# A change to a kernel

A Trainium2 kernel in raw Bass. Each change is traced through the code before it is run; then its result is given, and at the end why.

## The inputs

From the reference program:

~~~python
kernel_name = 'mk_xattn_ffn_d2_seqx_r4_f005d8'
~~~

The reference program's inputs, by name, type and shape:

~~~text
x: float32 [4, 512, 512]
ctx_1024: float32 [4, 512, 256]
L0_xattn_Wq: float32 [512, 2048]
L0_xattn_Wk: float32 [256, 2048]
L0_xattn_Wv: float32 [256, 2048]
L0_xattn_Wo: float32 [2048, 512]
L0_xattn_gq: float32 [128]
L0_xattn_gk: float32 [128]
L0_ffn_SU_ug: float32 [512]
L0_ffn_SU_dp: float32 [2048]
L0_ffn_Wscale_ug: float32 [4096]
L0_ffn_Wscale_dp: float32 [512]
L0_ffn_W_up: float32 [2048, 512]
L0_ffn_W_gate: float32 [2048, 512]
L0_ffn_W_down: float32 [512, 2048]
L1_xattn_in_proj_w: float32 [512, 256]
L1_xattn_conv_w: float32 [512, 4]
L1_xattn_conv_b: float32 [512]
L1_xattn_x_proj_w: float32 [48, 512]
L1_xattn_dt_proj_w: float32 [512, 16]
L1_xattn_dt_proj_b: float32 [512]
L1_xattn_A_log: float32 [512, 16]
L1_xattn_D: float32 [512]
L1_ffn_Wr: float32 [16, 512]
L1_ffn_bias: float32 [16]
L1_ffn_Wg: float32 [16, 512, 256]
L1_ffn_Wu: float32 [16, 512, 256]
L1_ffn_Wd: float32 [16, 256, 512]
L1_ffn_sWg: float32 [512, 256]
L1_ffn_sWu: float32 [512, 256]
L1_ffn_sWd: float32 [256, 512]
~~~

## The kernel

This version passes the check below. Parts that the changes do not touch are left out, as marked.

~~~python
from contextlib import ExitStack
import concourse.bass as bass
from concourse import mybir
F32 = mybir.dt.float32
F32R = mybir.dt.float32r
ALU = mybir.AluOpType
ACT = mybir.ActivationFunctionType
AX_X = mybir.AxisListType.X
P = 128
B = 4
S = 512
TB = S // P
DIM = 512
KD = DIM // P
CD = 256
KC = CD // P
# ... lines 17 to 19 left out
    def __init__(self, eng, sem, base=0):
        self.eng, self.sem, self.base, self.n = eng, sem, base, 0
# ... lines 22 to 39 left out
    def sb(self, name, shape, dt=F32):
        return self.stack.enter_context(self.nc.sbuf_tensor(f"{self.stage}_{name}", shape, dt))
# ... lines 42 to 46 left out
    def ps(self, name, shape, dt=F32):
        return self.stack.enter_context(self.nc.psum_tensor(f"{self.stage}_{name}", shape, dt))
    def sem(self, name):
        self.sems.append(self.nc.alloc_semaphore(f"{self.stage}_{name}"))
        return self.sems[-1]
# ... lines 52 to 56 left out
def split_product(pe, out, lhs, rhs, start, stop):
    (lh, ll), (rh, rl) = lhs, rhs
    pe.matmul(out, lh, rh, start=start, stop=False)
    pe.matmul(out, lh, rl, start=False, stop=False)
    return pe.matmul(out, ll, rh, start=False, stop=stop)
# ... lines 62 to 70 left out
        last = dve.tensor_tensor(out, out, work, ALU.mult)
        own.after(last)
def stage_norm(nc, stage, xs, xT, ident, x=None, ctx=None, ctxT=None, rowsout=None):
    with Scope(nc, stage) as m:
        ident_sb = m.sb("ident", [P, P])
# ... lines 76 to 85 left out
        s_ident = m.sem("ident_in")
# ... lines 87 to 195 left out
def stage_attention(nc, xs, xT, ctxT, Wq, Wk, Wv, Wo, gq, gk, W_gate, W_up, guT, ident):
    D = P
    HP = 2
# ... lines 199 to 202 left out
    scale = D ** -0.5
# ... lines 204 to 210 left out
    with Scope(nc, "att") as m:
        ident_sb = m.sb("ident", [P, P])
# ... lines 213 to 240 left out
        bias = m.sb("bias", [P, TB * HP])
# ... lines 242 to 247 left out
        s_const = m.sem("const_in")
# ... lines 249 to 281 left out
        with m.block() as block:
# ... lines 283 to 325 left out
            def _(pe):
# ... lines 327 to 350 left out
                def turn_k(h, bank):
                    for t in range(TB):
                        tr = pe.transpose(ps_w[bank][:, t * P:(t + 1) * P], kn[:, t, h, :], ident_sb[:, :])
                    tr.then_inc(s_kt, 1)
                def sums_q():
                    for n in range(HP * TB):
                        h, t = divmod(n, TB)
                        mm = pe.matmul(ps_o[:, n:n + 1], qsq[:, h, t * P:(t + 1) * P], ones[:, :], start=True, stop=True)
                    mm.then_inc(s_ss, 1)
                def turn_p(i, b, h, k):
# ... lines 361 to 364 left out
                    for t in range(TB):
                        tr = pe.transpose(ps_pt[(b + n) % 2][:, t, :], probs[:, h * TB + t, k * P:(k + 1) * P], ident_sb[:, :])
                    tr.then_inc(s_pt, 1)
                def turn_ffn(hp, i, b):
                    pe.wait_ge(s_fraw, 16 * (i + 1))
                    pe.wait_ge(s_ptlo, TURNS * i + TB + 1)
                    for k in range(KD):
                        tr = pe.transpose(ps_pt[(b + TB) % 2][:, k, :], fraw[:, k * P:(k + 1) * P], ident_sb[:, :])
                    tr.then_inc(s_pt, 1)
                def pv(i, h):
                    pe.wait_ge(s_ptlo, TURNS * i + (TB + 1) * h + TB + 2)
                    d = slice(h * D, (h + 1) * D)
                    for k in range(TB):
                        mm = split_product(pe, ps_o[:, :], (v[:, 0, k, d], v[:, 1, k, d]),
                                           (pT[:, 0, k, :], pT[:, 1, k, :]), k == 0, k == TB - 1)
                    mm.then_inc(s_pv, 1)
                def project(hp, t, bank):
                    rows = slice(t * P, (t + 1) * P)
                    for h in range(HP):
                        mm = split_product(pe, ps_w[bank][:, :], (oT[:, 0, h, rows], oT[:, 1, h, rows]),
                                           (wo[:, hp % 2, 0, h, :], wo[:, hp % 2, 1, h, :]), h == 0, h == HP - 1)
                    mm.then_inc(s_y, 1)
                pe.wait_ge(s_const, 48)
# ... lines 388 to 408 left out
                def iteration(hp, b, last):
# ... lines 410 to 434 left out
                    turn_p(i, b, 0, 2)
                    turn_p(i, b, 0, 3)
# ... lines 437 to 442 stand in the diff
                    if not last:
                        pe.wait_ge(s_kn, j + 1)
# ... lines 445 to 451 stand in the diff
                        pe.wait_ge(s_qlo, 2 * j + 2)
                        kv(cx, "v", 0, 0, s_v)
# ... lines 454 to 480 left out
            def _(act):
                def copy_k(j, half):
                    act.wait_ge(s_k, 2 * j + half + 1)
                    act.copy(kn[:, 2 * half:2 * half + 2, :, :], ps_w[half][:, :]).then_inc(s_kc, 1)
                def q_parts(j, h):
                    bank = ps_w[(2, 0)[h]]
                    act.wait_ge(s_q, 2 * j + h + 1)
                    act.copy(qT[:, 0, h, :], bank[:, :]).then_inc(s_qhi, 1)
                    act.activation(qsq[:, h, :], bank[:, :], ACT.Square).then_inc(s_qsq, 1)
                def kt_hi(j, h):
                    act.wait_ge(s_kt, 2 * j + h + 1)
                    act.activation(kT[:, 0, h, :], ps_w[1 + h][:, :], ACT.Copy, scale=gain[:, 0:1]).then_inc(s_kthi, 1)
                def v_hi(j, half):
                    act.wait_ge(s_v, 2 * j + half + 1)
                    act.copy(v[:, 0, 2 * half:2 * half + 2, :], ps_w[half][:, :]).then_inc(s_vhi, 1)
                def exp(i, n):
                    act.wait_ge(s_max, 8 * i + n + 1)
                    act.activation(probs[:, n, :], ps_s[n % 2][:, :], ACT.Exp, bias=bias[:, n:n + 1],
                                   scale=rq[:, n:n + 1], accum_out=sums[:, n:n + 1]).then_inc(s_exp, 1)
                def pt_hi(i, b, h, k):
                    n = (TB + 1) * h + k
                    act.wait_ge(s_pt, TURNS * i + n + 1)
                    act.copy(pT[:, 0, k, :], ps_pt[(b + n) % 2][:, :, :]).then_inc(s_pthi, 1)
                def ffn_hi(hp, i, b):
                    act.wait_ge(s_pt, TURNS * i + TB + 1)
                    act.wait_ge(s_fst, 16 * (i + 1))
                    act.copy(fT[:, 0, :, :], ps_pt[(b + TB) % 2][:, :, :]).then_inc(s_fhi, 1)
                def o_hi(i, h):
                    act.wait_ge(s_pv, 2 * i + h + 1)
                    act.copy(oT[:, 0, h, :], ps_o[:, :]).then_inc(s_ohi, 1)
# ... lines 511 to 523 left out
                def iteration(hp, b, last):
# ... lines 525 to 539 left out
                    if not last:
                        q_parts(j, 0)
# ... lines 542 to 552 stand in the diff
                    if not last:
                        v_hi(j, 0)
# ... lines 555 to 560 left out
            def _(pool):
# ... lines 562 to 568 left out
                def newton(own, out, value, guess, work):
                    cur = guess
                    for _ in range(NEWTON):
# ... lines 572 to 575 left out
                        own.mark(pool.tensor_scalar(work, work, -0.5, 1.5, ALU.mult, ALU.add))
# ... lines 577 to 617 left out
            def _(dve):
                def split_w(own, hp, cols):
                    dve.wait_ge(s_raw, 48 * (hp + 1))
                    own.after(dve.tensor_copy(w[:, 0, cols], raw[:, cols]))
                    dve.tensor_tensor(w[:, 1, cols], raw[:, cols], w[:, 0, cols].bitcast(F32),
                                      ALU.subtract).then_inc(s_w, 1)
                KV, Q = slice(NQ, NQ + 2 * NKV), slice(0, NQ)
                def split_wo(own, hp):
                    dve.wait_ge(s_rawo, 16 * (hp + 1))
                    own.after(dve.tensor_copy(wo[:, hp % 2, 0, :, :], raw_o[:, :, :]))
                    dve.tensor_tensor(wo[:, hp % 2, 1, :, :], raw_o[:, :, :], wo[:, hp % 2, 0, :, :].bitcast(F32),
                                      ALU.subtract).then_inc(s_wo, 1)
                def row_max(own, i, n):
                    dve.wait_ge(s_s, 8 * i + n + 1)
                    own.after(dve.tensor_reduce(nmax[:, n:n + 1], ps_s[n % 2][:, :], AX_X, ALU.max, negate=True))
                    dve.tensor_tensor(bias[:, n:n + 1], nmax[:, n:n + 1], rq[:, n:n + 1], ALU.mult).then_inc(s_max, 1)
# ... lines 634 to 655 left out
                def kt_lo(j, h):
                    dve.wait_ge(s_kthi, 2 * j + h + 1)
                    dve.scalar_tensor_tensor(kT[:, 1, h, :], ps_w[1 + h][:, :], gain[:, 0:1],
                                             kT[:, 0, h, :].bitcast(F32), ALU.mult, ALU.subtract).then_inc(s_ktlo, 1)
                def v_lo(j, half):
                    dve.wait_ge(s_vhi, 2 * j + half + 1)
                    rows = slice(2 * half, 2 * half + 2)
                    dve.tensor_tensor(v[:, 1, rows, :], ps_w[half][:, :].rearrange("p (a n) -> p a n", a=2),
                                      v[:, 0, rows, :].bitcast(F32), ALU.subtract).then_inc(s_vlo, 1)
                def sum_q(own, j):
                    dve.wait_ge(s_ss, j + 1)
                    ins = dve.tensor_scalar(qss[:, :], ps_o[:, 0:TB * HP], 1.0 / D, RMS_EPS, ALU.mult, ALU.add)
# ... lines 668 to 670 left out
                def pt_lo(i, b, h, k):
                    dve.wait_ge(s_pthi, 8 * i + 4 * h + k + 1)
                    dve.tensor_tensor(pT[:, 1, k, :], ps_pt[(b + (TB + 1) * h + k) % 2][:, :, :].rearrange("p t n -> p (t n)"),
                                      pT[:, 0, k, :].bitcast(F32), ALU.subtract).then_inc(s_ptlo, 1)
                def ffn_lo(i, b):
                    dve.wait_ge(s_fhi, i + 1)
                    dve.tensor_tensor(fT[:, 1, :, :], ps_pt[(b + TB) % 2][:, :, :], fT[:, 0, :, :].bitcast(F32),
                                      ALU.subtract).then_inc(s_ptlo, 1)
                def o_lo(i, h):
                    dve.wait_ge(s_ohi, 2 * i + h + 1)
                    dve.tensor_tensor(oT[:, 1, h, :], ps_o[:, :], oT[:, 0, h, :].bitcast(F32),
                                      ALU.subtract).then_inc(s_olo, 1)
                def add_y(i, b, t):
                    dve.wait_ge(s_y, 4 * i + t + 1)
                    row = xs[:, b * TB + t, :]
                    dve.tensor_tensor(row, ps_w[(2, 0, 1, 2)[t]][:, :], row, ALU.add).then_inc(s_yadd, 1)
# ... lines 687 to 692 left out
                dve.wait_ge(s_const, 48)
                dve.scalar_tensor_tensor(gain[:, :], gains[:, 0:1], scale, gains[:, 1:2], ALU.mult,
# ... lines 695 to 713 left out
                def iteration(own, hp, b, last):
# ... lines 715 to 737 left out
                        q_lo(j, 0)
                    row_recip(i, 7)
# ... lines 740 to 750 stand in the diff
                    if not last:
                        sum_q(own, j)
# ... lines 753 to 778 left out
STATES = 16
RANK = 16
ET = DIM // P
def stage_prep(nc, xs, uT0, hs, wdT, W_down, Wscale_dp, SU, ctxT, in_proj, conv_w, conv_b, x_proj, dt_proj, dt_bias,
               u_d, delta_d, du_d, bc_d, ident, had):
    INTER = W_down.shape[1]
    NB = INTER // P
    AG = NB // KD
    LEVELS = NB.bit_length() - 1
    assert LEVELS % 2 == 0
    NX = RANK + 2 * STATES
    TAPS = conv_w.shape[1]
    SC = DIM ** -0.5
    with Scope(nc, "prep") as m:
        ident_sb = m.sb("ident", [P, P])
        had_f = m.sb("had_f", [P, P])
        had_r = m.sb("had", [P, P], F32R)
# ... lines 796 to 804 stand in the diff
        dt_raw = m.sb("dt_raw", [P, ET, RANK])
        inT = m.sb("inT", [P, 2, KC, DIM], F32R)
        xT = m.sb("xT", [P, ET, NX])
        dtT = m.sb("dtT", [RANK, DIM])
        taps = m.sb("taps", [P, ET, TAPS])
# ... lines 810 to 816 stand in the diff
        soft = m.sb("soft", [P, ET, S])
        relu = [m.sb(f"relu{i}", [P, ET, S]) for i in range(2)]
        du = m.sb("du", [P, ET, S])
# ... lines 820 to 823 left out
        newton = m.sb("newton", [P, TB])
        rstd = m.sb("rstd", [P, TB])
# ... lines 826 to 839 stand in the diff
        s_t, s_te, s_tl = m.sem("turned"), m.sem("turned_out"), m.sem("turned_lo")
        s_cx = [m.sem(f"cx_in{i}") for i in range(2)]
        s_x, s_conv, s_u, s_dve = m.sem("x"), m.sem("conv"), m.sem("u"), m.sem("dve_steps")
        s_d, s_dbl = m.sem("dbl_made"), m.sem("dbl_copied")
        s_z, s_mag, s_relu = m.sem("z"), m.sem("mag_done"), m.sem("relu_done")
        s_ex, s_soft, s_delta, s_du = m.sem("exp_done"), m.sem("ln_done"), m.sem("delta_done"), m.sem("du_done")
        s_st = [m.sem(f"stored_{n}") for n in ("bc", "delta", "du")]
        s_ust = [m.sem(f"stored_u{i}") for i in range(2)]
        s_rs, s_nrm, s_tr, s_nT = m.sem("rstd_done"), m.sem("normed"), m.sem("transposed"), m.sem("transposed_out")
        s_rot, s_rhi, s_rlo = m.sem("rotated"), m.sem("rotated_hi"), m.sem("rotated_lo")
        with m.block() as block:
# ... lines 851 to 859 stand in the diff
                    sp.dma_start(cx[b % 2][:, :, :, :].bitcast(F32), ctxT[b]).then_inc(s_cx[b % 2], 16)
                def store_u(b):
                    sp.wait_ge(s_u, ET * (b + 1))
                    sp.dma_start(u_d[b], us[b % 2][:, :, :]).then_inc(s_ust[b % 2], 16)
                def store_bc(b):
                    sp.wait_ge(s_dbl, b + 1)
                    sp.dma_start(bc_d[b], dbl[RANK:NX, :]).then_inc(s_st[0], 16)
                def store_delta(b):
                    sp.wait_ge(s_delta, b + 1)
                    sp.dma_start(delta_d[b], relu[b % 2][:, :, :]).then_inc(s_st[1], 16)
                    sp.wait_ge(s_du, b + 1)
                    sp.dma_start(du_d[b], du[:, :, :]).then_inc(s_st[2], 16)
# ... lines 872 to 903 stand in the diff
                store_bc(2)
                store_down(3)
                store_u(3)
                store_delta(2)
                store_bc(3)
                store_delta(3)
                for q in s_st:
                    sp.wait_ge(q, 16 * B)
                for i in range(2):
                    sp.wait_ge(s_ust[i], 16 * B // 2)
                sp.wait_ge(s_wst, 16 * KD)
            @block.tensor
            def _(pe):
                def turn_down(n):
                    k, g = divmod(n, AG)
                    if g == 0:
                        pe.wait_ge(s_ws, k + 1)
                    if n >= 2:
# ... lines 922 to 944 stand in the diff
                    pe.wait_ge(s_u, ET * (b + 1))
                    if b:
                        pe.wait_ge(s_dbl, b)
                    for t in range(ET):
                        mm = pe.matmul(ps_d[0:NX, :], xT[:, t, :], us[b % 2][:, t, :], start=(t == 0), stop=(t == ET - 1))
                    mm.then_inc(s_d, 1)
                def step_size(b, t):
                    n = b * ET + t
                    if t == 0:
# ... lines 954 to 959 stand in the diff
                    pe.wait_ge(s_nrm, t + 1)
                    if t >= 2:
                        pe.wait_ge(s_nT, t - 1)
                    for k in range(KD):
                        tr = pe.transpose(turned[t % 2][:, k * P:(k + 1) * P], normed[t % 2][:, k * P:(k + 1) * P], ident_sb[:, :])
                    tr.then_inc(s_tr, 1)
                def rotate(o):
                    if o == 0:
                        pe.wait_ge(s_hs, 2 * KD)
                    if o < 2:
                        pe.wait_ge(s_nT, TB)
                    else:
                        pe.wait_ge(s_rlo, o - 1)
                    for k in range(KD):
# ... lines 974 to 1046 stand in the diff
                        act.wait_ge(s_st[0], 16 * b)
                        act.wait_ge(s_z, ET * b)
                    act.copy(dbl[:, :], ps_d[0:NX, :]).then_inc(s_dbl, 1)
                def parts(b, t):
                    n = b * ET + t
                    act.wait_ge(s_z, n + 1)
                    if b and t == 0:
                        act.wait_ge(s_soft, b)
                    act.activation(mag[:, t, :], ps_z[n % 2][:, :], ACT.Abs, bias=db[:, t:t + 1]).then_inc(s_mag, 1)
                    if b >= 2 and t == 0:
                        act.wait_ge(s_st[1], 16 * (b - 1))
                        act.wait_ge(s_du, b - 1)
                    act.activation(relu[b % 2][:, t, :], ps_z[n % 2][:, :], ACT.Relu, bias=db[:, t:t + 1]).then_inc(s_relu, 1)
                def softplus(b):
                    act.wait_ge(s_mag, ET * (b + 1))
                    act.activation(mag[:, :, :], mag[:, :, :], ACT.Exp, scale=-1.0).then_inc(s_ex, 1)
# ... lines 1063 to 1069 stand in the diff
                    if t >= 2:
                        act.wait_ge(s_tr, t - 1)
                    act.activation(normed[t % 2][:, :], xs[:, t, :], ACT.Identity, bias=shift[:, t:t + 1],
                                   scale=rstd[:, t:t + 1]).then_inc(s_nrm, 1)
# ... lines 1074 to 1130 stand in the diff
                        for two, op in ((0, ALU.add), (1, ALU.subtract)):
                            pool.tensor_tensor(d_v[:, :, two, :], s_v[:, :, 0, :], s_v[:, :, 1, :], op).then_inc(s_bf, 1)
            @block.vector
            def _(dve):
# ... lines 1135 to 1148 stand in the diff
                        ins = dve.scalar_tensor_tensor(c[:, j:S], x[:, 0:S - j], taps[:, t, i:i + 1], c[:, j:S], ALU.mult, ALU.add)
                        if j < TAPS - 1:
# ... lines 1151 to 1164 stand in the diff
                    own.wait()
                    for t in range(TB):
                        own.mark(dve.bn_aggr(meanvar[:, t, :], stats[:, t, :]))
                    own.wait()
                    own.after(dve.tensor_scalar(var_eps[:, :], meanvar[:, :, 1], LN_EPS, None, ALU.add))
                    newton_rsqrt(dve, own, rstd[:, :], var_eps[:, :], guess[:, :], newton[:, :])
                    dve.scalar_tensor_tensor(shift[:, :], meanvar[:, :, 0], -1.0, rstd[:, :], ALU.mult,
                                             ALU.mult).then_inc(s_rs, 1)
                def rotated_lo(o):
# ... lines 1174 to 1205 stand in the diff
    INTER = SU_dp.shape[0]
    BLOCKS = INTER // P
    ALL = B * BLOCKS
    CHUNK = 4
    UNITS = BLOCKS * ET
    GU, ROWS, RING, BANKS = 3, 3, 4, 2
    DELTAS, DUS = 6, 8
    LAG = CHUNK - 1
    SC = DIM ** -0.5
    assert BLOCKS == STATES
    def unit(q):
        p, k = divmod(q, UNITS)
# ... lines 1218 to 1222 left out
    with Scope(nc, "mix") as m:
        ident_sb = m.sb("ident", [P, P])
# ... lines 1225 to 1237 left out
        work = [m.sb(f"work{i}", [P, DIM]) for i in range(2)]
# ... lines 1239 to 1241 left out
        wd = [m.sb(f"wd{i}", [P, CHUNK, DIM]) for i in range(2)]
        sil = [m.sb(f"sil{i}", [P, S]) for i in range(2)]
        hT = [m.sb(f"hT{i}", [P, CHUNK, S]) for i in range(2)]
        delta = [m.sb(f"delta{i}", [P, S]) for i in range(DELTAS)]
        du = [m.sb(f"du{i}", [P, S]) for i in range(DUS)]
# ... lines 1247 to 1249 left out
        ps_g = [m.ps(f"gate{i}", [P, S]) for i in range(2)]
        ps_u = m.ps("up", [P, S])
        ps_y = m.ps("down", [P, DIM])
        state = [m.ps(f"state{i}", [P, S]) for i in range(BANKS)]
        spare = [m.ps(f"spare{i}", [P, DIM]) for i in range(2)]
        s_const = m.sem("const_in")
# ... lines 1256 to 1260 left out
        s_delta = [m.sem(f"delta_in{i}") for i in range(DELTAS)]
        s_du = [m.sem(f"du_in{i}") for i in range(DUS)]
        s_u = [m.sem(f"u_in{i}") for i in range(2)]
# ... lines 1264 to 1269 left out
        s_rot, s_rhi, s_rlo = m.sem("rotated"), m.sem("rotated_hi"), m.sem("rotated_lo")
        s_skip, s_yd = m.sem("skipped"), m.sem("skip_added")
        s_z, s_gat, s_gt, s_res = m.sem("z_done"), m.sem("gated"), m.sem("gated_turned"), m.sem("res_done")
        with m.block() as block:
            @block.sync
            def _(sp):
# ... lines 1276 to 1283 left out
                def load_rows(g):
                    b, n = divmod(g, STATES)
# ... lines 1286 to 1384 left out
                def turn(b, t):
                    pe.wait_ge(s_nrm, TB * (b - 1) + t + 1)
                    if t >= 2:
                        pe.wait_ge(s_nT, TB * (b - 1) + t - 1)
                    elif b >= 2:
                        pe.wait_ge(s_rlo, KD * (b - 1))
                        if b >= 3:
                            pe.wait_ge(s_res, TB * (b - 2))
                    for k in range(KD):
                        tr = pe.transpose(spare[t % 2][:, k * P:(k + 1) * P], work[t % 2][:, k * P:(k + 1) * P], ident_sb[:, :])
                    tr.then_inc(s_tr, 1)
                def rotate(b, o):
                    if o < 2:
                        pe.wait_ge(s_nT, TB * b)
                    else:
                        pe.wait_ge(s_rlo, KD * (b - 1) + o - 1)
                    for k in range(KD):
                        g = 0 if hadamard_sign(k, o) > 0 else 1
                        mm = pe.matmul(spare[o % 2][:, :], hs[:, g, k, :], normT[:, k, :], start=(k == 0), stop=(k == KD - 1))
                    mm.then_inc(s_rot, 1)
# ... lines 1405 to 1476 left out
                def norm(b, t):
                    if t == 0:
                        act.wait_ge(s_rs, b)
                    if t >= 2:
                        act.wait_ge(s_tr, TB * (b - 1) + t - 1)
                    elif b >= 2:
                        act.wait_ge(s_yd, ET * (b - 2) + t + 3)
                    act.activation(work[t % 2][:, :], xs[:, b * TB + t, :], ACT.Identity, bias=shift[:, t:t + 1],
                                   scale=rstd[:, t:t + 1]).then_inc(s_nrm, 1)
# ... lines 1486 to 1491 left out
                def rotated(b, o):
                    act.wait_ge(s_rot, KD * (b - 1) + o + 1)
                    if b >= 2:
                        act.wait_ge(s_up, BLOCKS * (b - 1))
                    act.activation(uT[b % 2][:, 0, o, :], spare[o % 2][:, :], ACT.Copy, scale=SC).then_inc(s_rhi, 1)
# ... lines 1497 to 1669 left out
                def rotated_lo(b, o):
                    dve.wait_ge(s_rhi, KD * (b - 1) + o + 1)
                    dve.scalar_tensor_tensor(uT[b % 2][:, 1, o, :], spare[o % 2][:, :], SC,
                                             uT[b % 2][:, 0, o, :].bitcast(F32), ALU.mult, ALU.subtract).then_inc(s_rlo, 1)
# ... lines 1674 to 1741 left out
def stage_shared_router(nc, xs, x, xT, gate_w, up_w, down_w, Wr, bias, ident, iota, before, token, plan):
    N = B * TB
# ... lines 1744 to 1752 left out
        ident_sb = m.sb("ident", [P, P])
        iota_sb = m.sb("iota", [P, P])
        before_sb = m.sb("before", [P, P])
        ones = m.sb("ones", [P, P])
        token_sb = m.sb("token", [P, N])
        bias_sb = m.sb("bias", [P, EXPERTS])
# ... lines 1759 to 1792 left out
        pair = m.ps("pair", [P, 2, N, EXPERTS])
# ... lines 1794 to 1800 left out
        s_in = m.sem("in")
        s_t, s_whi, s_wlo, s_l = m.sem("turned"), m.sem("w_hi"), m.sem("w_lo"), m.sem("logits_done")
        s_st = m.sem("stored")
# ... lines 1804 to 1808 left out
        s_g, s_u, s_silu, s_lift = m.sem("gate_made"), m.sem("up_made"), m.sem("silu_done"), m.sem("up_copied")
# ... lines 1810 to 2036 left out
        ident_sb = m.sb("ident", [P, P])
# ... lines 2038 to 2042 left out
        xT = [m.sb(f"xT{i}", [P, 2, KD, P], F32R) for i in range(2)]
# ... lines 2044 to 2046 left out
        ps_x = [m.ps(f"x{i}", [P, KD, P]) for i in range(2)]
# ... lines 2048 to 2062 left out
        s_st = m.sem("stored")
# ... lines 2064 to 2237 left out
        s_first, s_sum, s_st = m.sem("first_added"), m.sem("summed"), m.sem("stored")
# ... lines 2239 to 2280 left out
    u_d, delta_d, du_d = (scratch(n, (B, P, ET, S)) for n in ("u_d", "delta_d", "du_d"))
# ... lines 2282 to 2331 left out
~~~

## The check

Each version is built for the chip and then run in the instruction-level simulator with its race detector on. The run must end, and the outputs must be finite and agree with the reference within bounds. A version can fail by a data race, a semaphore race, a deadlock, NaN or inf, wrong values, a read of memory that it has not written, or a refusal by the build. The simulator fills memory that was never written with NaN and refuses most reads of bytes that still belong to an earlier tile.

## Change 1, to the kernel above

~~~diff
--- before.py
+++ after.py
@@ -437,6 +437,7 @@
                     if not last:
                         pe.wait_ge(s_kc, 2 * j + 1)
                         queries(1, 0)
+                    turn_ffn(hp, i, b)
                     pe.wait_ge(s_vlo, 2 * i + 2)
                     pe.wait_ge(s_olo, 2 * i + 2)
                     pv(i, 0)
@@ -445,7 +446,6 @@
                         turn_k(0, 1)
                         pe.wait_ge(s_qlo, 2 * j + 1)
                         turn_k(1, 2)
-                    turn_ffn(hp, i, b)
                     turn_p(i, b, 1, 0)
                     turn_p(i, b, 1, 1)
                     if not last:
@@ -542,11 +542,11 @@
                     exp(i, 7)
                     if not last:
                         q_parts(j, 1)
+                    ffn_hi(hp, i, b)
                     o_hi(i, 0)
                     if not last:
                         kt_hi(j, 0)
                         kt_hi(j, 1)
-                    ffn_hi(hp, i, b)
                     for k in range(TB):
                         pt_hi(i, b, 1, k)
                     o_hi(i, 1)
@@ -740,11 +740,11 @@
                     if not last:
                         scale_k(j)
                         q_lo(j, 1)
+                    ffn_lo(i, b)
                     o_lo(i, 0)
                     if not last:
                         kt_lo(j, 0)
                         kt_lo(j, 1)
-                    ffn_lo(i, b)
                     pt_lo(i, b, 1, 0)
                     pt_lo(i, b, 1, 1)
                     pt_lo(i, b, 1, 2)
@@ -796,9 +796,8 @@
         su = m.sb("su", [P, KD])
         dscale = m.sb("dscale", [P, KD])
         dsc = m.sb("dsc", [P, KD])
-        wraw = [m.sb(f"wraw{i}", [P, INTER]) for i in range(2)]
-        dT = [m.sb(f"dT{i}", [P, 2, DIM], F32R) for i in range(2)]
-        fly = [m.sb(f"fly{i}", [P, INTER]) for i in range(2)]
+        wraw = [m.sb(f"wraw{k}", [P, INTER]) for k in range(KD)]
+        dT = m.sb("dT", [P, 2, 2, DIM], F32R)
         half = m.sb("half", [P, INTER])
         in_raw = m.sb("in_raw", [P, ET, CD])
         x_raw = m.sb("x_raw", [NX, DIM])
@@ -810,7 +809,7 @@
         cb = m.sb("conv_b", [P, ET])
         db = m.sb("dt_b", [P, ET])
         cx = [m.sb(f"cx{i}", [P, 2, KC, S], F32R) for i in range(2)]
-        conv = [m.sb(f"conv{i}", [P, S]) for i in range(2)]
+        conv = [m.sb(f"conv{i}", [P, S]) for i in range(3)]
         us = [m.sb(f"u{i}", [P, ET, S]) for i in range(2)]
         dbl = m.sb("dbl", [NX, S])
         mag = m.sb("mag", [P, ET, S])
@@ -826,14 +825,13 @@
         shift = m.sb("shift", [P, TB])
         normed = [m.sb(f"normed{i}", [P, DIM]) for i in range(2)]
         normT = wraw[0][:, :].rearrange("p (k n) -> p k n", k=KD)
-        ps_x = [m.ps(f"x{i}", [P, S]) for i in range(2)]
+        ps_x = [m.ps(f"x{i}", [P, S]) for i in range(3)]
         ps_d = m.ps("dbl_ps", [P, S])
         ps_z = [m.ps(f"z{i}", [P, S]) for i in range(2)]
         turned = [m.ps(f"turned{i}", [P, DIM]) for i in range(2)]
-        rot = m.ps("rot", [P, DIM])
-        s_const, s_in = m.sem("const_in"), m.sem("weights_in")
+        s_dsin, s_ident, s_hin, s_su, s_in = (m.sem(f"{n}_in") for n in ("dscale", "ident", "had", "su", "weights"))
         s_had, s_hs, s_dsc = m.sem("had_rounded"), m.sem("had_signed"), m.sem("dscale_done")
-        s_wraw = [m.sem(f"wraw_in{i}") for i in range(2)]
+        s_wraw = [m.sem(f"wraw_in{k}") for k in range(KD)]
         s_ws, s_dt, s_dhi, s_dlo = m.sem("w_scaled"), m.sem("down_turned"), m.sem("down_hi"), m.sem("down_lo")
         s_dr, s_dout, s_bf = m.sem("down_rotated"), m.sem("down_out"), m.sem("butterflies")
         s_wst = m.sem("down_stored")
@@ -851,9 +849,7 @@
             @block.sync
             def _(sp):
                 def load_down(k):
-                    if k >= 2:
-                        sp.wait_ge(s_dt, AG * (k - 1))
-                    sp.dma_start(wraw[k % 2][:, :], W_down[k * P:(k + 1) * P, :]).then_inc(s_wraw[k % 2], 16)
+                    sp.dma_start(wraw[k][:, :], W_down[k * P:(k + 1) * P, :]).then_inc(s_wraw[k], 16)
                 def load_ctx(b):
                     if b >= 2:
                         sp.wait_ge(s_x, ET * (b - 1))
@@ -872,32 +868,32 @@
                 def store_down(k):
                     sp.wait_ge(s_bf, 2 * LEVELS * (k + 1))
                     sp.dma_start(wdT[:, :, k * P:(k + 1) * P],
-                                 fly[k % 2][:, :].rearrange("p (a n) -> p a n", n=P)).then_inc(s_wst, 16)
-                sp.dma_start(dscale[:, :], Wscale_dp.rearrange("(k p) -> p k", p=P), allow_slow_non_contiguous=True).then_inc(s_const, 16)
+                                 wraw[k][:, :].rearrange("p (a n) -> p a n", n=P)).then_inc(s_wst, 16)
+                sp.dma_start(dscale[:, :], Wscale_dp.rearrange("(k p) -> p k", p=P), allow_slow_non_contiguous=True).then_inc(s_dsin, 16)
                 load_down(0)
-                sp.dma_start(ident_sb[:, :], ident).then_inc(s_const, 16)
-                sp.dma_start(had_f[:, :], had).then_inc(s_const, 16)
+                sp.dma_start(ident_sb[:, :], ident).then_inc(s_ident, 16)
+                sp.dma_start(had_f[:, :], had).then_inc(s_hin, 16)
+                load_down(1)
                 sp.dma_start(in_raw[:, :, :], in_proj.rearrange("(t p) d -> p t d", p=P)).then_inc(s_in, 16)
                 sp.dma_start(x_raw[:, :], x_proj).then_inc(s_in, 16)
                 sp.dma_start(dt_raw[:, :, :], dt_proj.rearrange("(t p) r -> p t r", p=P)).then_inc(s_in, 16)
-                load_ctx(0)
+                load_down(2)
                 sp.dma_start(taps[:, :, :], conv_w.rearrange("(t p) r -> p t r", p=P)).then_inc(s_in, 16)
                 sp.dma_start(cb[:, :], conv_b.rearrange("(t p) -> p t", p=P), allow_slow_non_contiguous=True).then_inc(s_in, 16)
                 sp.dma_start(db[:, :], dt_bias.rearrange("(t p) -> p t", p=P), allow_slow_non_contiguous=True).then_inc(s_in, 16)
-                sp.dma_start(su[:, :], SU.rearrange("(k p) -> p k", p=P), allow_slow_non_contiguous=True).then_inc(s_const, 16)
-                load_down(1)
+                load_down(3)
+                load_ctx(0)
+                sp.dma_start(su[:, :], SU.rearrange("(k p) -> p k", p=P), allow_slow_non_contiguous=True).then_inc(s_su, 16)
                 load_ctx(1)
-                load_down(2)
-                load_down(3)
                 store_down(0)
+                load_ctx(2)
                 store_u(0)
-                load_ctx(2)
                 store_bc(0)
                 store_down(1)
+                load_ctx(3)
                 store_u(1)
                 store_delta(0)
                 store_bc(1)
-                load_ctx(3)
                 store_down(2)
                 store_u(2)
                 store_delta(1)
@@ -922,23 +918,23 @@
                         pe.wait_ge(s_dlo, n - 1)
                     for i in range(KD):
                         a = g * KD + i
-                        tr = pe.transpose(turned[n % 2][:, i * P:(i + 1) * P], wraw[k % 2][:, a * P:(a + 1) * P], ident_sb[:, :])
+                        tr = pe.transpose(turned[n % 2][:, i * P:(i + 1) * P], wraw[k][:, a * P:(a + 1) * P], ident_sb[:, :])
                     tr.then_inc(s_dt, 1)
                 def rotate_down(n):
                     pe.wait_ge(s_dlo, n + 1)
-                    if n:
-                        pe.wait_ge(s_dout, n)
-                    pe.matmul(rot[:, :], had_r[:, :], dT[n % 2][:, 0, :], start=True, stop=False)
-                    pe.matmul(rot[:, :], had_r[:, :], dT[n % 2][:, 1, :], start=False, stop=True).then_inc(s_dr, 1)
-                def channels(b, t):
-                    n = b * ET + t
+                    if n >= 2:
+                        pe.wait_ge(s_dout, n - 1)
+                    pe.matmul(ps_z[n % 2][:, :], had_r[:, :], dT[:, n % 2, 0, :], start=True, stop=False)
+                    pe.matmul(ps_z[n % 2][:, :], had_r[:, :], dT[:, n % 2, 1, :], start=False, stop=True).then_inc(s_dr, 1)
+                def channels(n):
+                    b, t = divmod(n, ET)
                     if t == 0:
                         pe.wait_ge(s_cx[b % 2], 16 * (b // 2 + 1))
-                    if n >= 2:
-                        pe.wait_ge(s_conv, n - 1)
+                    if n >= 3:
+                        pe.wait_ge(s_conv, n - 2)
                     cols = slice(t * P, (t + 1) * P)
                     for k in range(KC):
-                        mm = split_product(pe, ps_x[n % 2][:, :], (inT[:, 0, k, cols], inT[:, 1, k, cols]),
+                        mm = split_product(pe, ps_x[n % 3][:, :], (inT[:, 0, k, cols], inT[:, 1, k, cols]),
                                            (cx[b % 2][:, 0, k, :], cx[b % 2][:, 1, k, :]), k == 0, k == KC - 1)
                     mm.then_inc(s_x, 1)
                 def low_rank(b):
@@ -954,6 +950,8 @@
                         pe.wait_ge(s_dbl, b + 1)
                     if n >= 2:
                         pe.wait_ge(s_relu, n - 1)
+                    else:
+                        pe.wait_ge(s_dout, KD * AG)
                     pe.matmul(ps_z[n % 2][:, :], dtT[:, t * P:(t + 1) * P], dbl[0:RANK, :], start=True,
                               stop=True).then_inc(s_z, 1)
                 def turn(t):
@@ -974,73 +972,72 @@
                         g = 0 if hadamard_sign(k, o) > 0 else 1
                         mm = pe.matmul(turned[o % 2][:, :], hs[:, g, k, :], normT[:, k, :], start=(k == 0), stop=(k == KD - 1))
                     mm.then_inc(s_rot, 1)
-                pe.wait_ge(s_const, 64)
+                pe.wait_ge(s_ident, 16)
+                turn_down(0)
+                turn_down(1)
                 pe.wait_ge(s_had, 1)
-                turn_down(0)
-                pe.wait_ge(s_in, 16 * 6)
-                for k in range(KC):
-                    if k:
-                        pe.wait_ge(s_tl, k)
-                    for t in range(ET):
-                        tr = pe.transpose(ps_d[:, t * P:(t + 1) * P], in_raw[:, t, k * P:(k + 1) * P], ident_sb[:, :])
-                    tr.then_inc(s_t, 1)
-                turn_down(1)
-                rotate_down(0)
-                pe.wait_ge(s_tl, KC)
-                for t in range(ET):
-                    tr = pe.transpose(ps_d[:, t * NX:(t + 1) * NX], x_raw[:, t * P:(t + 1) * P], ident_sb[0:NX, 0:NX])
-                tr.then_inc(s_t, 1)
-                channels(0, 0)
-                pe.wait_ge(s_te, KC + 1)
-                for t in range(ET):
-                    tr = pe.transpose(ps_d[0:RANK, t * P:(t + 1) * P], dt_raw[:, t, :], ident_sb[:, :])
-                tr.then_inc(s_t, 1)
+                for n in range(KD * AG):
+                    rotate_down(n)
+                    if n + 2 < KD * AG:
+                        turn_down(n + 2)
+                    if n == 5:
+                        pe.wait_ge(s_in, 16 * 6)
+                        for t in range(ET):
+                            tr = pe.transpose(ps_d[:, t * P:(t + 1) * P], in_raw[:, t, 0:P], ident_sb[:, :])
+                        tr.then_inc(s_t, 1)
+                    if n == 7:
+                        pe.wait_ge(s_tl, 1)
+                        for t in range(ET):
+                            tr = pe.transpose(ps_d[:, t * P:(t + 1) * P], in_raw[:, t, P:2 * P], ident_sb[:, :])
+                        tr.then_inc(s_t, 1)
+                    if n == 9:
+                        pe.wait_ge(s_tl, KC)
+                        for t in range(ET):
+                            tr = pe.transpose(ps_d[:, t * NX:(t + 1) * NX], x_raw[:, t * P:(t + 1) * P], ident_sb[0:NX, 0:NX])
+                        tr.then_inc(s_t, 1)
+                    if n == 11:
+                        pe.wait_ge(s_te, KC + 1)
+                        for t in range(ET):
+                            tr = pe.transpose(ps_d[0:RANK, t * P:(t + 1) * P], dt_raw[:, t, :], ident_sb[:, :])
+                        tr.then_inc(s_t, 1)
+                    if n >= KD * AG - 3:
+                        channels(n - (KD * AG - 3))
                 pe.wait_ge(s_te, KC + 2)
-                for r in range(B + 1):
-                    if r:
-                        low_rank(r - 1)
-                    for t in range(ET):
-                        n = 2 * (ET * r + t)
-                        if r < 2:
-                            if n + 2 < KD * AG:
-                                turn_down(n + 2)
-                            rotate_down(n + 1)
-                        if r < B and r + t:
-                            channels(r, t)
-                        if r < 2 and n + 3 < KD * AG:
-                            turn_down(n + 3)
-                            rotate_down(n + 2)
-                        if r:
-                            step_size(r - 1, t)
-                        if r == 2:
-                            turn(t)
-                        if r == 3:
-                            rotate(t)
+                for s in range(B * ET + 4):
+                    b, t = divmod(s - ET, ET)
+                    if s + 3 < B * ET:
+                        channels(s + 3)
+                    if b >= 0:
+                        if t == 0:
+                            low_rank(b)
+                        if t == 1:
+                            step_size(b, 0)
+                            step_size(b, 1)
+                        if t == 2:
+                            step_size(b, 2)
+                            step_size(b, 3)
+                    if s < TB:
+                        turn(s)
+                    if 8 <= s < 8 + KD:
+                        rotate(s - 8)
             @block.scalar
             def _(act):
-                def scale_down(k):
-                    if k == 0:
-                        act.wait_ge(s_dsc, 1)
-                    act.wait_ge(s_wraw[k % 2], 16 * (k // 2 + 1))
-                    act.activation(wraw[k % 2][:, :], wraw[k % 2][:, :], ACT.Copy, scale=dsc[:, k:k + 1]).then_inc(s_ws, 1)
                 def down_hi(n):
                     act.wait_ge(s_dt, n + 1)
                     if n >= 2:
                         act.wait_ge(s_dr, n - 1)
-                    act.copy(dT[n % 2][:, 0, :], turned[n % 2][:, :]).then_inc(s_dhi, 1)
+                    act.copy(dT[:, n % 2, 0, :], turned[n % 2][:, :]).then_inc(s_dhi, 1)
                 def down_out(n):
                     k, g = divmod(n, AG)
                     act.wait_ge(s_dr, n + 1)
-                    if k >= 2 and g == 0:
-                        act.wait_ge(s_wst, 16 * (k - 1))
-                    act.copy(fly[k % 2][:, g * DIM:(g + 1) * DIM], rot[:, :]).then_inc(s_dout, 1)
+                    act.copy(wraw[k][:, g * DIM:(g + 1) * DIM], ps_z[n % 2][:, :]).then_inc(s_dout, 1)
                 def u(b, t):
                     n = b * ET + t
                     act.wait_ge(s_conv, n + 1)
                     if b >= 2 and t == 0:
                         act.wait_ge(s_ust[b % 2], 16 * (b // 2))
                         act.wait_ge(s_du, b - 1)
-                    act.activation(us[b % 2][:, t, :], conv[n % 2][:, :], ACT.Silu, bias=cb[:, t:t + 1]).then_inc(s_u, 1)
+                    act.activation(us[b % 2][:, t, :], conv[n % 3][:, :], ACT.Silu, bias=cb[:, t:t + 1]).then_inc(s_u, 1)
                 def low_rank(b):
                     act.wait_ge(s_d, b + 1)
                     if b:
@@ -1063,7 +1060,11 @@
                     act.wait_ge(s_ex, b + 1)
                     if b:
                         act.wait_ge(s_delta, b)
-                    act.activation(soft[:, :, :], mag[:, :, :], ACT.Ln, bias=1.0).then_inc(s_soft, 1)
+                    if b < B - 1:
+                        act.activation(soft[:, :, :], mag[:, :, :], ACT.Ln, bias=1.0).then_inc(s_soft, 1)
+                    else:
+                        for t in range(ET):
+                            act.activation(soft[:, t, :], mag[:, t, :], ACT.Ln, bias=1.0).then_inc(s_soft, 1)
                 def norm(t):
                     if t == 0:
                         act.wait_ge(s_rs, 1)
@@ -1074,57 +1075,57 @@
                 def norm_out(t):
                     act.wait_ge(s_tr, t + 1)
                     if t == 0:
-                        act.wait_ge(s_dt, KD * AG)
+                        act.wait_ge(s_wst, 16)
                     act.copy(normT[:, :, t * P:(t + 1) * P],
                              turned[t % 2][:, :].rearrange("p (k n) -> p k n", k=KD)).then_inc(s_nT, 1)
                 def rotated(o):
                     act.wait_ge(s_rot, o + 1)
                     act.activation(uT0[:, 0, o, :], turned[o % 2][:, :], ACT.Copy, scale=SC).then_inc(s_rhi, 1)
-                scale_down(0)
                 down_hi(0)
-                act.wait_ge(s_in, 16 * 6)
-                for k in range(KC):
-                    act.wait_ge(s_t, k + 1)
-                    act.copy(inT[:, 0, k, :], ps_d[:, :]).then_inc(s_te, 1)
                 down_hi(1)
-                down_out(0)
-                act.wait_ge(s_t, KC + 1)
-                act.copy(xT[:, :, :], ps_d[:, 0:ET * NX].rearrange("p (t n) -> p t n", t=ET)).then_inc(s_te, 1)
-                act.wait_ge(s_t, KC + 2)
-                act.copy(dtT[:, :], ps_d[0:RANK, :]).then_inc(s_te, 1)
-                scale_down(1)
-                for r in range(B + 1):
-                    if r:
-                        low_rank(r - 1)
-                    for t in range(ET):
-                        n = 2 * (ET * r + t)
-                        if r < 2:
-                            if n + 2 < KD * AG:
-                                down_hi(n + 2)
-                            down_out(n + 1)
-                        if n == 4 or n == 8:
-                            scale_down(n // 4 + 1)
-                        if r < B:
-                            u(r, t)
-                        if r < 2 and n + 3 < KD * AG:
-                            down_hi(n + 3)
-                            down_out(n + 2)
-                        if r:
-                            parts(r - 1, t)
-                        if r == 2:
-                            norm(t)
-                            norm_out(t)
-                        if r == 3:
-                            rotated(t)
-                    if r:
-                        softplus(r - 1)
+                for n in range(KD * AG):
+                    down_out(n)
+                    if n + 2 < KD * AG:
+                        down_hi(n + 2)
+                    if n == 5:
+                        act.wait_ge(s_t, 1)
+                        act.copy(inT[:, 0, 0, :], ps_d[:, :]).then_inc(s_te, 1)
+                    if n == 7:
+                        act.wait_ge(s_t, 2)
+                        act.copy(inT[:, 0, 1, :], ps_d[:, :]).then_inc(s_te, 1)
+                    if n == 9:
+                        act.wait_ge(s_t, KC + 1)
+                        act.copy(xT[:, :, :], ps_d[:, 0:ET * NX].rearrange("p (t n) -> p t n", t=ET)).then_inc(s_te, 1)
+                    if n == 11:
+                        act.wait_ge(s_t, KC + 2)
+                        act.copy(dtT[:, :], ps_d[0:RANK, :]).then_inc(s_te, 1)
+                for s in range(B * ET + 4):
+                    b, t = divmod(s - ET, ET)
+                    if s < TB:
+                        norm(s)
+                    if s < B * ET:
+                        u(s // ET, s % ET)
+                    if 1 <= s <= TB:
+                        norm_out(s - 1)
+                    if b >= 0:
+                        if t == 1:
+                            low_rank(b)
+                        if t == 2:
+                            parts(b, 0)
+                            parts(b, 1)
+                        if t == 3:
+                            parts(b, 2)
+                            parts(b, 3)
+                            softplus(b)
+                    if 9 <= s < 9 + KD:
+                        rotated(s - 9)
             @block.gpsimd
             def _(pool):
                 for k in range(KD):
                     pool.wait_ge(s_dout, AG * (k + 1))
                     for level in range(LEVELS):
                         width = P << level
-                        pair = (fly[k % 2], half) if level % 2 == 0 else (half, fly[k % 2])
+                        pair = (wraw[k], half) if level % 2 == 0 else (half, wraw[k])
                         s_v, d_v = (x[:, :].rearrange("p (g two w) -> p g two w", two=2, w=width) for x in pair)
                         if k + level:
                             pool.wait_ge(s_bf, 2 * (LEVELS * k + level))
@@ -1135,14 +1136,14 @@
                 own = Steps(dve, s_dve)
                 def down_lo(n):
                     dve.wait_ge(s_dhi, n + 1)
-                    dve.tensor_tensor(dT[n % 2][:, 1, :], turned[n % 2][:, :], dT[n % 2][:, 0, :].bitcast(F32),
+                    dve.tensor_tensor(dT[:, n % 2, 1, :], turned[n % 2][:, :], dT[:, n % 2, 0, :].bitcast(F32),
                                       ALU.subtract).then_inc(s_dlo, 1)
                 def convolve(b, t):
                     n = b * ET + t
                     dve.wait_ge(s_x, n + 1)
-                    if n >= 2:
-                        dve.wait_ge(s_u, n - 1)
-                    c, x = conv[n % 2], ps_x[n % 2]
+                    if n >= 3:
+                        dve.wait_ge(s_u, n - 2)
+                    c, x = conv[n % 3], ps_x[n % 3]
                     own.after(dve.tensor_scalar(c[:, :], x[:, :], taps[:, t, TAPS - 1:TAPS], None, ALU.mult))
                     for j in range(1, TAPS):
                         i = TAPS - 1 - j
@@ -1151,14 +1152,20 @@
                             own.after(ins)
                     ins.then_inc(s_conv, 1)
                 def step_sizes(b):
-                    dve.wait_ge(s_relu, ET * (b + 1))
-                    dve.wait_ge(s_soft, b + 1)
+                    delta = relu[b % 2]
                     if b:
                         dve.wait_ge(s_st[2], 16 * b)
-                    delta = relu[b % 2]
-                    dve.tensor_tensor(delta[:, :, :], delta[:, :, :], soft[:, :, :], ALU.add).then_inc(s_delta, 1)
-                    dve.wait_ge(s_delta, b + 1)
-                    dve.tensor_tensor(du[:, :, :], delta[:, :, :], us[b % 2][:, :, :], ALU.mult).then_inc(s_du, 1)
+                    if b < B - 1:
+                        dve.wait_ge(s_soft, b + 1)
+                        dve.tensor_tensor(delta[:, :, :], delta[:, :, :], soft[:, :, :], ALU.add).then_inc(s_delta, 1)
+                        dve.wait_ge(s_delta, b + 1)
+                        dve.tensor_tensor(du[:, :, :], delta[:, :, :], us[b % 2][:, :, :], ALU.mult).then_inc(s_du, 1)
+                    else:
+                        for t in range(ET):
+                            dve.wait_ge(s_soft, b + t + 1)
+                            dve.tensor_tensor(delta[:, t, :], delta[:, t, :], soft[:, t, :], ALU.add).then_inc(s_delta, 1)
+                            dve.wait_ge(s_delta, b + t + 1)
+                            dve.tensor_tensor(du[:, t, :], delta[:, t, :], us[b % 2][:, t, :], ALU.mult).then_inc(s_du, 1)
                 def spread():
                     for t in range(TB):
                         own.mark(dve.bn_stats(stats[:, t, :], xs[:, t, :]))
@@ -1174,32 +1181,41 @@
                     dve.wait_ge(s_rhi, o + 1)
                     dve.scalar_tensor_tensor(uT0[:, 1, o, :], turned[o % 2][:, :], SC, uT0[:, 0, o, :].bitcast(F32),
                                              ALU.mult, ALU.subtract).then_inc(s_rlo, 1)
+                def scale_down(k):
+                    dve.wait_ge(s_wraw[k], 16)
+                    dve.tensor_scalar(wraw[k][:, :], wraw[k][:, :], dsc[:, k:k + 1], None, ALU.mult).then_inc(s_ws, 1)
+                dve.wait_ge(s_dsin, 16)
+                dve.tensor_scalar(dsc[:, :], dscale[:, :], INTER ** -0.5, None, ALU.mult).then_inc(s_dsc, 1)
+                dve.wait_ge(s_dsc, 1)
+                scale_down(0)
+                dve.wait_ge(s_hin, 16)
+                dve.tensor_copy(had_r[:, :], had_f[:, :]).then_inc(s_had, 1)
+                for n in range(KD * AG):
+                    down_lo(n)
+                    if n == 0:
+                        scale_down(1)
+                    if n == 4:
+                        scale_down(2)
+                    if n == 7:
+                        dve.wait_ge(s_te, 1)
+                        dve.tensor_tensor(inT[:, 1, 0, :], ps_d[:, :], inT[:, 0, 0, :].bitcast(F32), ALU.subtract).then_inc(s_tl, 1)
+                    if n == 8:
+                        scale_down(3)
+                    if n == 9:
+                        dve.wait_ge(s_te, 2)
+                        dve.tensor_tensor(inT[:, 1, 1, :], ps_d[:, :], inT[:, 0, 1, :].bitcast(F32), ALU.subtract).then_inc(s_tl, 1)
                 spread()
-                dve.wait_ge(s_const, 64)
-                dve.tensor_scalar(dsc[:, :], dscale[:, :], INTER ** -0.5, None, ALU.mult).then_inc(s_dsc, 1)
-                dve.tensor_copy(had_r[:, :], had_f[:, :]).then_inc(s_had, 1)
+                dve.wait_ge(s_su, 16)
                 for k in range(KD):
                     dve.tensor_scalar(hs[:, 0, k, :], had_f[:, :], su[:, k:k + 1], None, ALU.mult).then_inc(s_hs, 1)
                     dve.tensor_scalar(hs[:, 1, k, :], had_f[:, :], su[:, k:k + 1], -1.0, ALU.mult, ALU.mult).then_inc(s_hs, 1)
-                down_lo(0)
-                for k in range(KC):
-                    dve.wait_ge(s_te, k + 1)
-                    dve.tensor_tensor(inT[:, 1, k, :], ps_d[:, :], inT[:, 0, k, :].bitcast(F32), ALU.subtract).then_inc(s_tl, 1)
-                dve.wait_ge(s_in, 16 * 6)
-                down_lo(1)
-                for r in range(B + 1):
-                    for t in range(ET):
-                        n = 2 * (ET * r + t)
-                        if r < 2 and n + 2 < KD * AG:
-                            down_lo(n + 2)
-                        if r < B:
-                            convolve(r, t)
-                        if r < 2 and n + 3 < KD * AG:
-                            down_lo(n + 3)
-                        if r >= 2 and t == 0:
-                            step_sizes(r - 2)
-                        if r == 3:
-                            rotated_lo(t)
+                for s in range(B * ET):
+                    convolve(s // ET, s % ET)
+                    if s >= 8 and s % ET == 0:
+                        step_sizes((s - 8) // ET)
+                    if 9 <= s < 9 + KD:
+                        rotated_lo(s - 9)
+                step_sizes(B - 2)
                 step_sizes(B - 1)
 EXPERTS = 16
 def stage_mix(nc, xs, uT0, hs, guT, wdT, Wscale_ug, SU_dp, A_log, skip, u_d, delta_d, du_d, bc_d, ident):
~~~

### Trace

1. Hunks in order.
- Attention PE, ACT and DVE: the FFN turn (`turn_ffn`, `ffn_hi`, `ffn_lo`; `ps_pt`, `fT`, `s_pt`, `s_ptlo`) moves ahead of `pv(i, 0)`, `o_hi` and `o_lo`.
- Prep buffers: four `wraw`, `fly` gone, one `dT`, three `conv`, three `ps_x`, `rot` gone. `s_const` splits into `s_dsin`, `s_ident`, `s_hin`, `s_su`; `s_wraw` becomes four.
- SP: `load_down` loses its wait, `store_down` reads `wraw[k]`, the queue order changes.
- PE: `rotate_down` writes `ps_z`, `channels` runs modulo 3, `step_size` gains a `s_dout` wait, the main order is new.
- ACT: `down_out` writes `wraw[k]`, the last `softplus` is cut in four, `norm_out` waits on `s_wst`, the order is new.
- Pool: butterflies between `wraw[k]` and `half`.
- DVE: `convolve` modulo 3, `step_sizes` cut in four for the last batch and without its `s_relu` wait, `scale_down` moved here, order new.

2. FFN turn. Does `pv(i, 0)` now count the wrong increments? It waits for `TURNS * i + TB + 2` and `turn_ffn` for `TURNS * i + TB + 1`. The FFN remains the fifth `s_ptlo` step of an iteration, between `(0,3)` and `(1,0)`, so the numbering holds. All three engines move it to the same place. The waits behind `s_fraw` and `s_fst` lie in omitted SP lines and stay undecided.

3. Space. `wraw` is 4 x 8192 = 32768 B, equal to the old `wraw` plus `fly`; `dT` remains 8192 B; `conv` grows by 2048 B. Total: wraw 32768, dT 8192, half 8192, in_raw 4096, x_raw 2048, inT 8192, dtT 2048, cx 16384, conv 6144, us 16384, dbl 2048, mag, soft and du 24576, relu 16384, normed 4096, the three 512 B matrices 1536, xT and dt_raw 1024, hs about 4096, xs 32768, uT0 16384. That is 207360 B, plus some hundreds for small tiles. The Trainium skill's SBUF page gives about 208 KiB (212992 B) usable, so the printed sizes fit. PSUM: 3 + 1 + 2 + 2 = 8 banks, exactly full.

4. Weight pipeline, with `AG` = 4, 16 groups, `LEVELS` = 4. PE `turn_down(0)` needs `s_ws` 1, given by DVE `scale_down(0)` after `s_dsin`. `rotate_down(0)` needs `s_had` and `s_dlo` 1; `turn_down(2)` needs `s_dlo` 1. `turn_down(4)`, `(8)`, `(12)` need `s_ws` 2, 3, 4, issued on DVE after `down_lo(0)`, `(4)`, `(8)`, while PE asks at n = 2, 6, 10. Each precedes its need.

5. In-place `wraw[k]`: may `down_out(n)` overwrite unread weights? It writes columns `g * DIM:(g + 1) * DIM`; `turn_down(n)` reads blocks `g*4..g*4+3`, the same columns. `down_out` waits `s_dr` n+1, and that matmul follows those transposes on PE, where matmuls complete in order. The other groups are disjoint columns.

6. `ps_d` chain. PE at n=5 transposes; ACT at n=5 copies (`s_te` 1); DVE at n=7 subtracts (`s_tl` 1); PE at n=7 waits `s_tl` 1 after `turn_down(9)`, which needs only `s_dlo` 8, already given. The second half reaches DVE at n=9, PE waits `s_tl` 2, and n=11 waits `s_te` 3. `channels(0..2)` come at n=13..15, after `s_tl` 2. No cycle.

7. `normT` overlays `wraw[0]`. `norm_out(0)` waits `s_wst` 16. Could `store_down(1)` supply part of those 16? SP issues it after `store_u(0)`, which waits `s_u` 4. `u(0,3)` is in ACT's trip s=3, behind `norm_out(0)` in trip s=1. The second store therefore cannot begin before the wait passed. `store_down(0)` needs only `s_bf` 8, whose four levels finish in `wraw[0]`; no cycle.

8. Rings of three. `channels(3)` waits `s_conv` 1, `convolve(3)` waits `s_u` 1: slot 0 is free in both. `channels(15)` waits `s_conv` 13, and slot 0 was last used by n=12. At the handover of `ps_z`, `step_size(0,0)` waits `s_dout` 16. `turn(0)` waits `s_nrm` 1, which follows `s_rs`, issued after `down_lo(15)`.

9. Steady state, possible cycles. `u(8)` waits `s_du` 1; DVE trip 8 does `convolve(8)` (needs `s_u` 6), then `step_sizes(0)` (needs `s_soft` 1 from ACT trip 7). `u(12)` waits `s_du` 2 from DVE trip 12, needing `s_soft` 2 from ACT trip 11. `rotate(2)` waits `s_rlo` 1, from DVE trip 9. `channels(12)` needs `load_ctx(3)`, which waits `s_x` 8 behind `store_down(1)`. All run forward.

10. Removed `s_relu` wait: is `relu[b % 2]` complete when DVE adds `soft`? The Relu calls precede Exp and Ln on ACT, whose queue is strict FIFO. `s_soft` is raised by Ln, and Ln itself waits on `s_ex`. PE already reuses `ps_z` through `s_relu`. This looks ordered, though only by ACT's in-order execution.

11. Last batch, b=3. Batches 0..2 give `s_soft`, `s_delta` and `s_du` the value 3. ACT then raises `s_soft` to 4, 5, 6, 7, and DVE waits `b + t + 1` = 4..7, which match. For each t, DVE writes `delta[:, t, :]` and `du[:, t, :]`, raising `s_delta` and `s_du` to 4, 5, 6, 7.

12. Who consumes these? SP's `store_delta(b)` is untouched: `sp.wait_ge(s_delta, b + 1)` then `sp.dma_start(delta_d[b], relu[b % 2][:, :, :])`. For b=3 it waits for 4, which the t=0 add alone reaches. The DMA then reads all four slices of `relu[1]` while DVE still has `delta[:, 1..3, :]` to write in place. `sp.wait_ge(s_du, b + 1)` is likewise met at 4, and the store reads all of `du` while slices 1..3 are unwritten for this batch.

13. Does something else order it? Before `store_delta(3)` SP has `store_u(3)` (`s_u` 16), `store_delta(2)` (`s_delta` 3) and `store_bc(3)` (`s_dbl` 4). None follows the t=1..3 work. The later waits on `s_st` come after the DMA. DVE's only wait on a store here is `s_st[2]` 48, for batch 2. Nothing orders the two sides.

14. Ranking. Steps 2 to 10 gave no earlier stop in the printed lines. Missing order on `relu[1]` and `du` slices 1..3 exists on every schedule; stale numbers would be its consequence. The detector should report an unordered SP DMA read against a DVE write in the prep stage's last batch. The forecast is a data race.

Verdict before the run: it fails with a data race (chance of passing: 4 in 100).

### Result

The version failed with a data race.

~~~text
RaceCondition: Single-core race (core 0)
WRITE(prep_relu1) without proper synchronization with prior op READ(prep_relu1) that updates prep_stored_delta to 64, but this WRITE only waited on prep_stored_delta >= 48 since its last clear or decrement (290 increments before that are not counted). The prior op is SDMA packets on HWDGE queue of SP (qSPDynamicHW) engines 0,1,2,3,4,5,6,7,8,9,10,11,12,13,14,15 (#188 on engine 0).
Prior Instruction I-6150 :  SP DMACopy wait:S[prep_delta_done]>=4 out=[dt.float32@delta_d_set+786432:[[2048, 128], [1, 2048]]] in=[dt.float32@prep_relu1_set:[[2048, 128], [1, 2048]]] queue=qSPDynamicHW mode=Copy oob_is_err=True cce_op=AluOpType.bypass single_packet=False ant_dge_precooked=True  update:S[prep_stored_delta]+=16
Current Instruction I-7105 : DVE TensorTensor wait:S[prep_ln_done]>=5 out=[dt.float32@prep_relu1_set+512:[[2048, 128], [1, 512]]] in=[dt.float32@prep_relu1_set+512:[[2048, 128], [1, 512]], dt.float32@prep_soft_set+512:[[2048, 128], [1, 512]]] op=AluOpType.add  update:S[prep_delta_done]++1
~~~

## Trying a fix

Step 12 found this fault. The read of `prep_relu1` is the SP store I-6150, which waits for `prep_delta_done` 4; the write I-7105 is DVE's t=1 add, behind `prep_ln_done` 5. The `s_du` wait has the same slip; both counts must reach 7.

~~~diff
--- before.py
+++ after.py
@@ -862,7 +862,8 @@
                     sp.dma_start(bc_d[b], dbl[RANK:NX, :]).then_inc(s_st[0], 16)
                 def store_delta(b):
-                    sp.wait_ge(s_delta, b + 1)
+                    done = b + 1 if b < B - 1 else b + ET
+                    sp.wait_ge(s_delta, done)
                     sp.dma_start(delta_d[b], relu[b % 2][:, :, :]).then_inc(s_st[1], 16)
-                    sp.wait_ge(s_du, b + 1)
+                    sp.wait_ge(s_du, done)
                     sp.dma_start(du_d[b], du[:, :, :]).then_inc(s_st[2], 16)
                 def store_down(k):
~~~

Both final stores now follow all four DVE slices: 3 + 4 = 7 increments. DVE needs only the batch 2 store of `du`, which SP issues earlier, so the longer waits close no cycle. Batches 0 to 2 keep their counts, and no buffer grows. The remaining risk is a later fault hidden by this one, at the stage end or in left-out lines. Chance of passing: 91 in 100.

The patched version passed the check.

The run confirms, in the simulator only, as nothing was run on a chip, that waiting for 7 orders both last stores after all four slices. The patch cures the fault and keeps the split across ACT and DVE. The stores stay whole-tile, as before the change, so no finished slice is stored while later ones are computed. The `du` wait was not tested alone, though the code shows the same gap there. The printed lines show no further place to mend.

## Why change 1 failed

The rule, from the code and the message: a counting wait covers only the work done when its value is reached. Before the change, one whole-tile add and one whole-tile multiply raised each count once per batch, so `b + 1` meant that the whole tile was ready.

A chip would be exposed too (not run): the wait orders slice 0 only, so `delta_d` could receive slices without `soft`, and `du_d` slices of batch 2.

The trace in hindsight. The forecast was right. Steps 11 to 13 decided it: the increments 4 to 7 set against the untouched `b + 1`, and the search for any other order. The message confirms the `relu[1]` pair; the `du` pair of step 12 is not in it, and the patched version orders that as well. The message's `prep_stored_delta >= 48` is no printed wait: DVE waits 48 on `s_st[2]`, and ACT waits at most 32 on `s_st[1]`, so that figure is likely derived by the checker. The pass bears out, for the simulator, the removed `s_relu` wait in step 10, that the buffers of step 3 fit, and that steps 4 to 9 missed no deadlock. Step 2 left the FFN load waits open because those lines are left out, and step 3 assumed about 4096 B for `hs`.

To carry over. When one whole-tile operation is split into slices that each raise the same semaphore, recompute every wait on it, on other engines too: an old threshold may be met by the first slice while the consumer still reads the whole tile. If the consumer is split as well, recount the final waits on its own semaphore.
